# A change to a kernel

A Trainium2 kernel in raw Bass for eight cores. Each change is traced through the code before it is run; then its result is given, and at the end why.

## The inputs

From the reference program:

~~~python
kernel_name = 'mk_macaron_d1_jaxref_1024_57edb3'
def setup_inputs(seed: int = 0):
    np.random.seed(seed)
    _w = jnp.asarray
    def _L0_attn_setup():
        import jax, jax.numpy as jnp
        import numpy as np
        MAX_DIST = 8
        GUIDANCE_WEIGHT = 0.4
        EPS_MAG = 1e-06
        EPS_COS = 1e-08
        EPS_WSUM = 1e-08
        key = jax.random.key(seed)
        k1, k2 = jax.random.split(key)
        embeddings = jax.random.normal(k1, (4, 2048, 1024), dtype=jnp.float32)
        guidance_trajectories = jax.random.normal(k2, (512, 1024), dtype=jnp.float32)
        return {'embeddings': embeddings, 'guidance_trajectories': guidance_trajectories}
    _L0_attn_in = _L0_attn_setup()
    def _L0_ffn_setup():
        import jax, jax.numpy as jnp
        import numpy as np
        EPS = 1e-08
        def _ternary_linear(x, w):
            alpha = jnp.mean(jnp.abs(w))
            w_t = jnp.sign(w) * (jnp.abs(w) > 0.5 * alpha).astype(w.dtype)
            w_q = w + jax.lax.stop_gradient(w_t - w)
            d = x.shape[-1]
            rms = jnp.sqrt(jnp.sum(x * x, axis=-1, keepdims=True)) / jnp.sqrt(jnp.asarray(d, x.dtype))
            x_norm = x / (rms + EPS)
            return jnp.einsum('bsd,fd->bsf', x_norm, w_q)
        key = jax.random.key(seed)
        k1, k2, k3 = jax.random.split(key, 3)
        d_model, d_ff = (1024, 4096)
        B, S = (4, 4096)
        x = jax.random.normal(k1, (B, S, d_model), dtype=jnp.float32)
        w_up = jax.random.normal(k2, (d_ff, d_model), dtype=jnp.float32) * 0.02
        w_down = jax.random.normal(k3, (d_model, d_ff), dtype=jnp.float32) * 0.02
        return {'x': x, 'w_up': w_up, 'w_down': w_down}
    _L0_ffn_in = _L0_ffn_setup()
    _d = {
        "L0_attn_embeddings": _L0_attn_in["embeddings"],
        "L0_attn_guidance_trajectories": _L0_attn_in["guidance_trajectories"],
        "L0_ffn_w_up": _L0_ffn_in["w_up"],
        "L0_ffn_w_down": _L0_ffn_in["w_down"],
    }
    _x0 = _d["L0_attn_embeddings"]
    _d["L0_attn_embeddings"] = jax.random.normal(jax.random.fold_in(jax.random.key(seed), 1), (8, 4096, 1024), dtype=_x0.dtype)
    del _x0
    return _d
~~~

## The kernel

This version passes the check below.

~~~python
import numpy as np
import concourse.bass as bass
import concourse.mybir as mybir
from concourse.bass_utils import run_bass_kernel_spmd
F32 = mybir.dt.float32
BF16 = mybir.dt.bfloat16
FP8 = mybir.dt.float8e4
AF = mybir.ActivationFunctionType
ALU = mybir.AluOpType
AX = mybir.AxisListType
S, D, G, F = 4096, 1024, 512, 4096
NCORE = 8
B = 256
DT, FT, GT = D // 128, F // 128, G // 128
NP = FT // 2
NQ = DT // 2
def wait(e, sem, value):
    if value > 0:
        e.wait_ge(sem, value)
def build(T=S):
    NB = T // B
    nc = bass.Bass("TRN2", target_bir_lowering=False)
    x_hbm = nc.dram_tensor("xT", [D, T], F32, kind="ExternalInput").ap()
    out_hbm = nc.dram_tensor("out", [D, T], F32, kind="ExternalOutput").ap()
    guid_hbm = nc.dram_tensor("guid", [G, D], F32, kind="ExternalInput").ap()
    guidT_hbm = nc.dram_tensor("guidT", [D, G], F32, kind="ExternalInput").ap()
    wup_hbm = nc.dram_tensor("wupT", [D, F], F32, kind="ExternalInput").ap()
    wdn_hbm = nc.dram_tensor("wdnT", [F, D], F32, kind="ExternalInput").ap()
    x_blk = x_hbm.rearrange("(t p) n -> p t n", p=128)
    out_blk = out_hbm.rearrange("(t p) n -> p t n", p=128)
    wup_v = wup_hbm.rearrange("(t p) f -> p t f", p=128)
    wdn_v = wdn_hbm.rearrange("(t p) d -> p t d", p=128)
    ARENA = 212544
    base, _ = nc.bump_sbuf(ARENA)
    off = [0]
    offs = {}
    def sb(name, cols, dtype, at=None):
        nbytes = cols * mybir.dt.size(dtype)
        if at is None:
            off[0] = (off[0] + 31) // 32 * 32
            at = off[0]
            off[0] += nbytes
        offs[name] = at
        return nc.alloc_sbuf_tensor_at(name, [128, cols], dtype, offset=base + at).ap()
    def tiles(ap, n):
        return ap.rearrange("p (t n) -> p t n", t=n)
    w8u = tiles(sb("w8u", DT * F, FP8), DT)
    w8d = tiles(sb("w8d", FT * D, FP8), FT)
    gsTf = sb("gsT", DT * G, F32)
    gsT = tiles(gsTf, DT)
    gd = tiles(sb("gd", GT * D, F32), GT)
    xn_h = sb("xn_h", DT * B, BF16)
    xn_l = sb("xn_l", DT * B, BF16)
    g_h = tiles(sb("g_h", FT * B, BF16), FT)
    g_l = tiles(sb("g_l", FT * B, BF16), FT)
    X = [sb(f"X{i}", DT * B, F32) for i in range(2)]
    cb = sb("cb", DT * B, F32)
    sq = sb("sq", DT * B, F32)
    dl = sb("dl", DT * B, F32)
    QTf = sb("QT", GT * B, F32, at=offs["dl"])
    QT = tiles(QTf, GT)
    YW = B + 8
    lnf = sb("ln", DT * YW, F32)
    ln = tiles(lnf, DT)
    P = [sb(f"P{i}", G, F32) for i in range(2)]
    gsq = sb("gsq", DT * G, F32, at=offs["g_h"])
    acc = sb("acc", 2 * B, F32)
    sA = sb("sA", B, F32)
    sB = sb("sB", B, F32)
    g32 = [sb(f"g32_{i}", 2 * B, F32) for i in range(2)]
    tern = sb("tern", 4096, FP8, at=offs["g32_0"])
    fA = sb("fA", B, F32)
    fB = sb("fB", B, F32)
    sS = sb("sS", B, F32)
    mg = sb("mg", B, F32)
    t2w = sb("t2w", YW, F32)
    t2k = sb("t2k", 7, F32)
    al = sb("al", B, F32)
    iw = sb("iw", B, F32)
    ones = sb("ones", 128, F32)
    bandC = sb("bandC", 128, F32)
    bandC0 = sb("bandC0", 128, F32)
    bandP = sb("bandP", 8, F32)
    bcs = [sb(f"bcs{i}", 128, F32) for i in range(2)]
    bps = [sb(f"bps{i}", 8, F32) for i in range(2)]
    qc = sb("qc", GT * 7, F32)
    lnc = sb("lnc", DT, F32)
    yc = sb("yc", DT * 7, F32)
    j8 = sb("j8", 8, F32)
    s8 = sb("s8", 8, F32)
    eps5 = sb("eps5", 1, F32)
    tiny = sb("tiny", 1, F32)
    wsum = sb("wsum", 128, F32)
    thr = sb("thr", 4, F32)
    cols = {n: sb(n, 2, F32) for n in ("mgc", "t2c", "imc", "anc", "rc", "mx", "nb", "sm", "be")}
    assert off[0] <= ARENA, f"SBUF over budget: {off[0]}"
    STG = offs["gsT"]
    stage = [sb(f"stage{i}", 4096, F32, at=STG + 16384 * i) for i in range(8)]
    assert STG + 8 * 16384 <= offs["g32_0"]
    junk = sb("junk", 4096, BF16, at=offs["w8d"])
    bank = [nc.alloc_psum_tensor(f"bank{i}", [128, 512], F32).ap() for i in range(8)]
    M, O, ST, SIM, IB = bank[0:2], bank[2:4], bank[4], bank[5:7], bank[7]
    INF = [IB, SIM[0], SIM[1], IB]
    FIRST = 29
    def sem(name):
        return nc.alloc_semaphore(name)
    s_const, s_band = sem("constants_made"), sem("bands_masked")
    s_wu = [sem(f"wup_piece_{i}") for i in range(8)]
    s_wd = [sem(f"wdn_piece_{i}") for i in range(8)]
    s_guid, s_guidT = sem("guid_loaded"), sem("guidT_loaded")
    s_cb, s_res = sem("x_loaded_for_norm"), [sem(f"x_loaded_residual_{i}") for i in range(2)]
    s_out = [sem(f"out_stored_{i}") for i in range(2)]
    s_ramp, s_abs, s_absd = sem("ramps_scaled"), sem("wup_abs_sums"), sem("wdn_abs_sums")
    s_th, s_thp, s_tu, s_td = sem("threshold_steps"), sem("threshold_spread"), sem("wup_ternary"), sem("wdn_ternary")
    s_gsq, s_gt, s_gn, s_grt, s_gi, s_gs = (sem("guid_squares"), sem("guid_square_tree"), sem("guid_norms_pe"),
                                           sem("guid_norm_root"), sem("guid_inverse"), sem("guid_scaled"))
    s_mm1, s_mm2, s_ssq = sem("first_matmul_pair"), sem("second_matmul_pair"), sem("gelu_square_sums")
    s_gelu, s_gsqr, s_rt = sem("gelu_pair"), sem("gelu_squared_pair"), sem("gelu_rms_root")
    s_hi, s_lo, s_acc = sem("gelu_high_pair"), sem("gelu_low_pair"), sem("gelu_square_added")
    s_sc, s_evm, s_x = sem("out_scale_steps"), sem("out_scaled_pair"), sem("residual_added_pair")
    s_xn, s_xh, s_xl = sem("rows_normalised"), sem("rows_high"), sem("rows_low")
    s_t1, s_m1, s_c1, s_q1, s_u1, s_v1, s_r1, s_a1 = (
        sem("n1_row_tree"), sem("n1_mean_pe"), sem("n1_centred"), sem("n1_squared"), sem("n1_square_tree"),
        sem("n1_var_pe"), sem("n1_roots"), sem("n1_scale_steps"))
    s_t2, s_m2, s_c2, s_q2, s_u2, s_v2, s_r2, s_a2 = (
        sem("n2_row_tree"), sem("n2_mean_pe"), sem("n2_centred"), sem("n2_squared"), sem("n2_square_tree"),
        sem("n2_var_pe"), sem("n2_roots"), sem("n2_scale_steps"))
    s_ta, s_ma, s_ca, s_qa, s_ua, s_va, s_ra, s_aa = (
        sem("na_row_tree"), sem("na_mean_pe"), sem("na_centred"), sem("na_squared"), sem("na_square_tree"),
        sem("na_var_pe"), sem("na_root"), sem("na_scale"))
    s_ln, s_lnc, s_dl, s_dq, s_ud, s_mag = (sem("ln_rows"), sem("ln_carried"), sem("steps_taken"),
                                           sem("steps_squared"), sem("step_square_tree"), sem("magnitudes_pe"))
    s_mr, s_th2 = sem("magnitude_roots"), sem("magnitude_tanh")
    s_tk = sem("tanh_carried")
    s_al, s_cc, s_y, s_yc, s_u, s_iw = (sem("alpha_steps"), sem("column_steps"), sem("weighted_steps"),
                                        sem("weighted_carried"), sem("window_sums"), sem("weight_sums"))
    s_sim, s_mx, s_nb, s_exp, s_rs, s_be, s_bd = (sem("sims_tile"), sem("sims_max"), sem("sims_bias"), sem("exp_tile"),
                                                  sem("exp_inverse"), sem("beta"), sem("band_scaled"))
    s_qt, s_qe, s_qf, s_inf, s_ie, s_iv = (sem("q_tile"), sem("q_evacuated"), sem("q_carried"), sem("influence_pair"),
                                          sem("influence_steps"), sem("attention_added"))
    def f1(b):
        return 0 if b == 0 else 2 * b - 1
    def f2(b):
        return 2 * b + 2 if b < NB - 1 else 2 * NB - 1
    def pairs(x):
        return x.rearrange("p (t n) -> p t n", t=2)
    def wide(x, n):
        return x.unsqueeze(1).to_broadcast([128, n, B])
    def sync_prog(e):
        for g in range(8):
            e.dma_start(out=tiles(stage[g], DT), in_=wup_v[:, :, g * 512:(g + 1) * 512]).then_inc(s_wu[g], 16)
        for g in range(8):
            e.wait_ge(s_tu, 2 * g + 2)
            e.dma_start(out=tiles(stage[g], 4), in_=wdn_v[:, 4 * g:4 * g + 4, :]).then_inc(s_wd[g], 16)
        e.wait_ge(s_td, 16)
        e.dma_start(out=tiles(cb, DT), in_=x_blk[:, :, 0:B]).then_inc(s_cb, 16)
        e.dma_start(out=gsT, in_=guidT_hbm.rearrange("(t p) g -> p t g", p=128)).then_inc(s_guidT, 16)
        e.dma_start(out=gd, in_=guid_hbm.rearrange("(t p) d -> p t d", p=128)).then_inc(s_guid, 16)
        for i in range(-1, NB):
            if i + 1 < NB:
                b = i + 1
                if b >= 2:
                    e.wait_ge(s_out[b % 2], 16 * (b // 2))
                e.dma_start(out=tiles(X[b % 2], DT),
                            in_=x_blk[:, :, b * B:(b + 1) * B]).then_inc(s_res[b % 2], 16)
            if i + 2 < NB:
                b = i + 2
                e.wait_ge(s_xl, f1(b - 1) + 1)
                e.dma_start(out=tiles(cb, DT), in_=x_blk[:, :, b * B:(b + 1) * B]).then_inc(s_cb, 16)
            if i >= 0:
                e.wait_ge(s_x, 4 * f2(i) + 4)
                e.dma_start(out=out_blk[:, :, i * B:(i + 1) * B], in_=tiles(X[i % 2], DT)).then_inc(s_out[i % 2], 16)
        for k in range(2):
            e.wait_ge(s_out[k], 16 * ((NB + 1 - k) // 2))
    def gpsimd_prog(e):
        e.memset(ones, 1.0 / D).then_inc(s_const, 1)
        e.memset(eps5, 1e-5).then_inc(s_const, 1)
        e.memset(tiny, 1e-30).then_inc(s_const, 1)
        e.iota(bandC, pattern=[[-1, 128]], base=7, channel_multiplier=1,
               allow_small_or_imprecise_dtypes=True).then_inc(s_const, 1)
        e.iota(bandP, pattern=[[-1, 8]], base=-121, channel_multiplier=1,
               allow_small_or_imprecise_dtypes=True).then_inc(s_const, 1)
        e.iota(j8, pattern=[[0, 8]], base=-1, channel_multiplier=1,
               allow_small_or_imprecise_dtypes=True).then_inc(s_const, 1)
        e.iota(s8, pattern=[[1, 8]], base=-1, channel_multiplier=0,
               allow_small_or_imprecise_dtypes=True).then_inc(s_const, 1)
        e.wait_ge(s_ramp, 3)
        e.affine_select(out=bandC, in_=bandC, pattern=[[-1, 128]], compare_op=ALU.is_ge, fill=0.0,
                        base=7, channel_multiplier=1).then_inc(s_band, 1)
        e.wait_ge(s_band, 1)
        e.affine_select(out=bandC, in_=bandC, pattern=[[1, 128]], compare_op=ALU.is_ge, fill=0.0,
                        base=0, channel_multiplier=-1).then_inc(s_band, 1)
        e.wait_ge(s_ramp, 6)
        e.affine_select(out=bandP, in_=bandP, pattern=[[-1, 8]], compare_op=ALU.is_ge, fill=0.0,
                        base=-121, channel_multiplier=1).then_inc(s_band, 1)
        e.wait_ge(s_ramp, 11)
        e.affine_select(out=j8, in_=j8, pattern=[[0, 8]], compare_op=ALU.is_ge, fill=0.0,
                        base=-1, channel_multiplier=1).then_inc(s_band, 1)
        e.wait_ge(s_band, 4)
        e.affine_select(out=j8, in_=j8, pattern=[[1, 8]], compare_op=ALU.is_ge, fill=0.0,
                        base=0, channel_multiplier=-1).then_inc(s_band, 1)
        e.wait_ge(s_ramp, 12)
        e.affine_select(out=bandC0, in_=bandC0, pattern=[[0, 128]], compare_op=ALU.is_ge, fill=0.0,
                        base=-1, channel_multiplier=1).then_inc(s_band, 1)
    def vector_prog(e):
        n = 0
        for t, made in ((bandC, 4), (bandP, 5)):
            e.wait_ge(s_const, made)
            e.tensor_scalar_mul(t, t, 0.9).then_inc(s_ramp, 1)
            e.wait_ge(s_ramp, n + 1)
            e.tensor_scalar_mul(t, t, 1.0 / 7.0).then_inc(s_ramp, 1)
            e.wait_ge(s_ramp, n + 2)
            e.tensor_scalar_add(t, t, 0.1).then_inc(s_ramp, 1)
            n += 3
        e.wait_ge(s_const, 7)
        e.tensor_scalar_max(s8, s8, 1.0).then_inc(s_ramp, 1)
        e.wait_ge(s_ramp, 7)
        e.reciprocal(s8, s8).then_inc(s_ramp, 1)
        e.tensor_scalar_mul(j8, j8, 0.9).then_inc(s_ramp, 1)
        e.wait_ge(s_ramp, 9)
        e.tensor_mul(j8, j8, s8).then_inc(s_ramp, 1)
        e.wait_ge(s_ramp, 10)
        e.tensor_scalar_add(j8, j8, 0.1).then_inc(s_ramp, 1)
        e.wait_ge(s_band, 2)
        e.tensor_copy(bandC0, bandC).then_inc(s_ramp, 1)
        e.wait_ge(s_band, 6)
        e.tensor_copy(bandC0[:, 0:8], j8).then_inc(s_ramp, 1)
        def threshold(k, n):
            e.tensor_reduce(thr[:, 0:1], wsum[:, 64 * k:64 * k + 64], AX.X, ALU.add).then_inc(s_th, 1)
            e.wait_ge(s_thp, k + 1)
            e.tensor_scalar_mul(thr[:, 1:2], ST[:, 0:1], 0.5 * D / float(F * D)).then_inc(s_th, 1)
            e.wait_ge(s_th, n + 2)
            e.tensor_scalar_mul(thr[:, 2:3], thr[:, 1:2], -1.0).then_inc(s_th, 1)
            e.wait_ge(s_th, n + 3)
        def ternary(g, src, dst, done):
            wait(e, done, 2 * g)
            e.tensor_scalar(tern, src, thr[:, 2:3], None, ALU.is_lt, saturate=False).then_inc(done, 1)
            e.wait_ge(done, 2 * g + 1)
            n_t = dst.shape[1]
            e.scalar_tensor_tensor(dst, tiles(src, n_t), thr[:, 1:2], tiles(tern, n_t),
                                   ALU.is_gt, ALU.subtract, saturate=False).then_inc(done, 1)
        for g in range(8):
            e.wait_ge(s_wu[g], 16)
            e.tensor_reduce(wsum[:, 8 * g:8 * g + 8], tiles(stage[g], 8), AX.X, ALU.add,
                            apply_absolute_value=True).then_inc(s_abs, 1)
        e.wait_ge(s_abs, 8)
        threshold(0, 0)
        for g in range(8):
            ternary(g, stage[g], w8u[:, :, g * 512:(g + 1) * 512], s_tu)
        e.wait_ge(s_absd, 64)
        threshold(1, 3)
        for g in range(8):
            ternary(g, stage[g], w8d[:, 4 * g:4 * g + 4, :], s_td)
        def tree(dst, src, done, n):
            e.tensor_add(dst[:, 0:4 * B], src[:, 0:4 * B], src[:, 4 * B:8 * B]).then_inc(done, 1)
            e.wait_ge(done, n + 1)
            e.tensor_add(dst[:, 0:2 * B], dst[:, 0:2 * B], dst[:, 2 * B:4 * B]).then_inc(done, 1)
            e.wait_ge(done, n + 2)
            e.tensor_add(dst[:, 0:B], dst[:, 0:B], dst[:, B:2 * B]).then_inc(done, 1)
        def to_rows(f, c, scale, s_scale, v):
            e.wait_ge(s_scale, v)
            e.tensor_mul(tiles(c, DT), tiles(c, DT), wide(scale, DT)).then_inc(s_xn, 1)
            e.wait_ge(s_xn, f + 1)
            wait(e, s_mm1, 16 * f)
            e.tensor_copy(xn_h, c).then_inc(s_xh, 1)
            e.wait_ge(s_xh, f + 1)
            e.tensor_sub(xn_l, c, xn_h).then_inc(s_xl, 1)
        def rms_scale(a, b, s_root, s_a, n):
            e.wait_ge(s_root, n + 2)
            e.scalar_tensor_tensor(a, b, 1e-8, a, ALU.mult, ALU.add).then_inc(s_a, 1)
            e.wait_ge(s_a, n + 1)
            e.reciprocal(a, a).then_inc(s_a, 1)
        def ffn_pair(f, p):
            k = 16 * f + p
            g = g32[p % 2]
            e.wait_ge(s_gelu, k + 1)
            wait(e, s_mm2, 4 * f)
            gh = g_h[:, 2 * p:2 * p + 2, :]
            gl = g_l[:, 2 * p:2 * p + 2, :]
            e.tensor_copy(gh, pairs(g)).then_inc(s_hi, 1)
            e.wait_ge(s_hi, k + 1)
            e.tensor_sub(gl, pairs(g), gh).then_inc(s_lo, 1)
            e.wait_ge(s_gsqr, k + 1)
            if p == 0:
                wait(e, s_ssq, f)
                e.tensor_copy(acc, g).then_inc(s_acc, 1)
            else:
                e.wait_ge(s_acc, k)
                e.tensor_add(acc, acc, g).then_inc(s_acc, 1)
        def ffn_scale(f):
            e.wait_ge(s_rt, f + 1)
            wait(e, s_x, 4 * f)
            e.tensor_scalar_add(sS, sS, 2e-8).then_inc(s_sc, 1)
            e.wait_ge(s_sc, 2 * f + 1)
            e.reciprocal(sS, sS).then_inc(s_sc, 1)
        def ffn_out(f, q, x, res):
            e.wait_ge(s_mm2, 4 * f + q + 1)
            if q == 0:
                e.wait_ge(s_sc, 2 * f + 2)
                if res is not None:
                    e.wait_ge(*res)
            o = O[q % 2]
            e.tensor_mul(pairs(o), pairs(o), wide(sS, 2)).then_inc(s_evm, 1)
            e.wait_ge(s_evm, 4 * f + q + 1)
            xs = x[:, 2 * q * B:(2 * q + 2) * B]
            e.tensor_add(xs, o, xs).then_inc(s_x, 1)
        def n1_mean(b):
            e.wait_ge(s_cb, 16 * (b + 1))
            if b >= 2:
                e.wait_ge(s_u, 8 * (b - 1))
            if b == 2:
                e.wait_ge(s_ie, FIRST)
            wait(e, s_v1, b)
            tree(lnf, cb, s_t1, 3 * b)
        def n1_centre(b):
            e.wait_ge(s_m1, b + 1)
            m = (SIM[0] if b >= 2 else ST)[:, 0:B]
            e.tensor_sub(tiles(cb, DT), tiles(cb, DT), wide(m, DT)).then_inc(s_c1, 1)
        def n1_var(b):
            e.wait_ge(s_q1, b + 1)
            tree(lnf, lnf, s_u1, 3 * b)
        def n1_rows(b):
            rms_scale(fA, fB, s_r1, s_a1, 2 * b)
            to_rows(f1(b), cb, fA, s_a1, 2 * b + 2)
        def n2_mean(b):
            e.wait_ge(s_iv, 4 * b + 4)
            tree(sq, X[b % 2], s_t2, 3 * b)
        def n2_centre(b):
            e.wait_ge(s_m2, b + 1)
            e.wait_ge(s_inf, 4 * b + 4)
            e.tensor_sub(tiles(dl, DT), tiles(X[b % 2], DT), wide(ST[:, 0:B], DT)).then_inc(s_c2, 1)
        def n2_var(b):
            e.wait_ge(s_q2, b + 1)
            tree(sq, sq, s_u2, 3 * b)
        def n2_rows(b):
            rms_scale(sA, sB, s_r2, s_a2, 2 * b)
            to_rows(f2(b), dl, sA, s_a2, 2 * b + 2)
        def na_mean(b):
            e.wait_ge(s_x, 4 * f1(b) + 4)
            wait(e, s_v2, b)
            tree(sq, X[b % 2], s_ta, 3 * b)
        def na_centre(b):
            e.wait_ge(s_ma, b + 1)
            e.wait_ge(s_v1, min(b + 2, NB))
            e.tensor_sub(ln[:, :, 1:B + 1], tiles(X[b % 2], DT), wide(ST[:, 0:B], DT)).then_inc(s_ca, 1)
        def na_var(b):
            e.wait_ge(s_qa, b + 1)
            tree(sq, sq, s_ua, 3 * b)
        def na_rows(b):
            e.wait_ge(s_ra, b + 1)
            e.reciprocal(sB, sB).then_inc(s_aa, 1)
            e.wait_ge(s_aa, b + 1)
            e.tensor_mul(ln[:, :, 1:B + 1], ln[:, :, 1:B + 1], wide(sB, DT)).then_inc(s_ln, 1)
        def na_steps(b):
            e.wait_ge(s_ln, b + 1)
            before = lnc.unsqueeze(2) if b else ln[:, :, 1:2]
            e.tensor_copy(ln[:, :, 0:1], before).then_inc(s_lnc, 1)
            e.wait_ge(s_lnc, 2 * b + 1)
            e.tensor_copy(lnc.unsqueeze(2), ln[:, :, B:B + 1]).then_inc(s_lnc, 1)
            e.tensor_sub(tiles(dl, DT), ln[:, :, 1:B + 1], ln[:, :, 0:B]).then_inc(s_dl, 1)
        def na_mag(b):
            e.wait_ge(s_dq, b + 1)
            tree(sq, sq, s_ud, 3 * b)
        def at_alpha(b):
            e.wait_ge(s_mr, 2 * b + 1)
            e.reciprocal(al, mg).then_inc(s_al, 1)
            e.wait_ge(s_th2, 2 * b + 1)
            e.wait_ge(s_al, 3 * b + 1)
            e.tensor_mul(al, al, t2w[:, 7:B + 7]).then_inc(s_al, 1)
            e.wait_ge(s_al, 3 * b + 2)
            e.scalar_tensor_tensor(al, mg, 1e-6, al, ALU.is_gt, ALU.mult).then_inc(s_al, 1)
        def at_columns(b):
            c, n = cols, 6 * b
            e.wait_ge(s_mr, 2 * b + 2)
            e.reciprocal(c["imc"], c["mgc"]).then_inc(s_cc, 1)
            e.wait_ge(s_cc, n + 1)
            e.tensor_mul(c["anc"], c["mgc"], c["imc"]).then_inc(s_cc, 1)
            e.wait_ge(s_cc, n + 2)
            e.tensor_scalar(c["anc"], c["anc"], 1e-8, 0.5, ALU.max, ALU.mult).then_inc(s_cc, 1)
            e.wait_ge(s_cc, n + 3)
            e.reciprocal(c["anc"], c["anc"]).then_inc(s_cc, 1)
            e.wait_ge(s_cc, n + 4)
            e.tensor_mul(c["rc"], c["imc"], c["anc"]).then_inc(s_cc, 1)
            e.wait_ge(s_cc, n + 5)
            e.scalar_tensor_tensor(c["rc"], c["mgc"], 1e-6, c["rc"], ALU.is_gt, ALU.mult).then_inc(s_cc, 1)
        def at_max(b, k):
            t = 2 * b + k
            e.wait_ge(s_sim, t + 1)
            e.reduce_max(cols["mx"][:, k:k + 1], SIM[k], AX.X).then_inc(s_mx, 1)
            e.wait_ge(s_mx, t + 1)
            e.wait_ge(s_cc, 6 * b + 6)
            e.scalar_tensor_tensor(cols["nb"][:, k:k + 1], cols["rc"][:, k:k + 1], -1.0, cols["mx"][:, k:k + 1],
                                   ALU.mult, ALU.mult).then_inc(s_nb, 1)
        def at_beta(b, k):
            t = 2 * b + k
            sl = slice(k, k + 1)
            e.wait_ge(s_exp, t + 1)
            e.reciprocal(cols["sm"][:, sl], cols["sm"][:, sl]).then_inc(s_rs, 1)
            e.wait_ge(s_rs, t + 1)
            e.scalar_tensor_tensor(cols["be"][:, sl], cols["t2c"][:, sl], 0.4, cols["sm"][:, sl],
                                   ALU.mult, ALU.mult).then_inc(s_be, 1)
            e.wait_ge(s_be, t + 1)
            if t >= 2:
                e.wait_ge(s_qt, t - 1)
            e.tensor_scalar(bcs[k], bandC0 if t == 0 else bandC, cols["be"][:, sl], None, ALU.mult)
            e.tensor_scalar(bps[k], bandP, cols["be"][:, sl], None, ALU.mult).then_inc(s_bd, 1)
        def at_weighted(b):
            y = ln
            e.wait_ge(s_al, 3 * b + 3)
            e.tensor_mul(y[:, :, 7:B + 7], tiles(dl, DT), wide(al, DT)).then_inc(s_y, 1)
            if b:
                e.wait_ge(s_yc, 2 * b)
                e.tensor_copy(y[:, :, 0:7], tiles(yc, DT)).then_inc(s_yc, 1)
                e.wait_ge(s_tk, 2 * b)
                e.tensor_copy(t2w[:, 0:7], t2k).then_inc(s_tk, 1)
            else:
                e.memset(y[:, :, 0:7], 0.0).then_inc(s_yc, 1)
                e.memset(t2w[:, 0:7], 0.0).then_inc(s_tk, 1)
            e.wait_ge(s_y, b + 1)
            e.wait_ge(s_yc, 2 * b + 1)
            e.tensor_copy(tiles(yc, DT), y[:, :, B:B + 7]).then_inc(s_yc, 1)
        W = [0.1 + 0.9 * k / 7.0 for k in range(8)]
        def at_window(b, ks):
            y, u = ln, tiles(sq, DT)
            for k in ks:
                src = y[:, :, k:k + B]
                if k == 0:
                    e.wait_ge(s_yc, 2 * b + 2)
                    e.wait_ge(s_mag, b + 1)
                    e.tensor_scalar(u, src, 0.6 * W[0], None, ALU.mult).then_inc(s_u, 1)
                else:
                    e.wait_ge(s_u, 8 * b + k)
                    e.scalar_tensor_tensor(u, src, 0.6 * W[k], u, ALU.mult, ALU.add).then_inc(s_u, 1)
        def at_first_window():
            y, u = ln, tiles(sq, DT)
            e.wait_ge(s_u, 8)
            e.memset(u[:, :, 0:8], 0.0).then_inc(s_ie, 1)
            n = 1
            for p in range(1, 8):
                for j in range(1, p + 1):
                    c = 0.1 + 0.9 * (j - 1) / max(p - 1, 1)
                    e.wait_ge(s_ie, n)
                    e.scalar_tensor_tensor(u[:, :, p:p + 1], y[:, :, 7 + j:8 + j], 0.6 * c, u[:, :, p:p + 1],
                                           ALU.mult, ALU.add).then_inc(s_ie, 1)
                    n += 1
            return n
        NW = 10
        def at_weights(b):
            n = b * NW + (29 if b else 0)
            e.wait_ge(s_th2, 2 * b + 1)
            e.wait_ge(s_tk, 2 * b + 1)
            e.tensor_copy(t2k, t2w[:, B:B + 7]).then_inc(s_tk, 1)
            for k in range(8):
                src = t2w[:, k:k + B]
                if k == 0:
                    e.wait_ge(s_yc, 2 * b + 2)
                    wait(e, s_iv, 4 * b)
                    e.tensor_scalar(iw, src, W[0], None, ALU.mult).then_inc(s_iw, 1)
                else:
                    e.wait_ge(s_iw, n)
                    e.scalar_tensor_tensor(iw, src, W[k], iw, ALU.mult, ALU.add).then_inc(s_iw, 1)
                n += 1
            if b == 0:
                e.wait_ge(s_iw, n)
                e.memset(iw[:, 0:8], 0.0).then_inc(s_iw, 1)
                n += 1
                for p in range(1, 8):
                    for j in range(1, p + 1):
                        c = 0.1 + 0.9 * (j - 1) / max(p - 1, 1)
                        e.wait_ge(s_iw, n)
                        e.scalar_tensor_tensor(iw[:, p:p + 1], t2w[:, 7 + j:8 + j], c, iw[:, p:p + 1],
                                               ALU.mult, ALU.add).then_inc(s_iw, 1)
                        n += 1
            e.wait_ge(s_iw, n)
            e.tensor_scalar_max(iw, iw, 1e-8).then_inc(s_iw, 1)
            e.wait_ge(s_iw, n + 1)
            e.reciprocal(iw, iw).then_inc(s_iw, 1)
        def iw_done(b):
            return (b + 1) * NW + 29
        def q_carry(b):
            e.wait_ge(s_qe, 2 * b + 2)
            k = tiles(ST[:, 0:56], 2)
            if b:
                e.wait_ge(s_qf, 3 * b)
                e.tensor_add(QT[:, :, 0:7], QT[:, :, 0:7], tiles(qc, GT)).then_inc(s_qf, 1)
            else:
                e.tensor_copy(QT[:, :, 0:7], QT[:, :, 0:7]).then_inc(s_qf, 1)
            e.tensor_add(QT[:, :, 128:135], QT[:, :, 128:135], tiles(k[:, 0, :], GT)).then_inc(s_qf, 1)
            e.wait_ge(s_qf, 3 * b + 1)
            e.tensor_copy(qc, k[:, 1, :]).then_inc(s_qf, 1)
        def at_out(b, q):
            n = FIRST + 8 * b + 2 * q
            sl = slice(2 * q * B, (2 * q + 2) * B)
            e.wait_ge(s_inf, 4 * b + q + 1)
            if q == 0:
                e.wait_ge(s_u, 8 * b + 8)
                e.wait_ge(s_iw, iw_done(b))
                e.wait_ge(s_ie, FIRST)
            e.tensor_add(sq[:, sl], INF[q], sq[:, sl]).then_inc(s_ie, 1)
            e.wait_ge(s_ie, n + 1)
            e.tensor_mul(tiles(sq[:, sl], 2), tiles(sq[:, sl], 2), wide(iw, 2)).then_inc(s_ie, 1)
            e.wait_ge(s_ie, n + 2)
            e.tensor_add(X[b % 2][:, sl], X[b % 2][:, sl], sq[:, sl]).then_inc(s_iv, 1)
        e.wait_ge(s_td, 16)
        n1_mean(0)
        n1_centre(0)
        n1_var(0)
        n1_rows(0)
        e.wait_ge(s_gsq, 1)
        e.tensor_add(gsq[:, 0:2048], gsq[:, 0:2048], gsq[:, 2048:4096]).then_inc(s_gt, 1)
        e.wait_ge(s_gt, 1)
        e.tensor_add(gsq[:, 0:1024], gsq[:, 0:1024], gsq[:, 1024:2048]).then_inc(s_gt, 1)
        e.wait_ge(s_gt, 2)
        e.tensor_add(gsq[:, 0:512], gsq[:, 0:512], gsq[:, 512:1024]).then_inc(s_gt, 1)
        e.wait_ge(s_grt, 1)
        e.tensor_scalar_max(gsq[:, 512:1024], gsq[:, 512:1024], 1e-8).then_inc(s_gi, 1)
        e.wait_ge(s_gi, 1)
        e.reciprocal(gsq[:, 512:1024], gsq[:, 512:1024]).then_inc(s_gi, 1)
        e.wait_ge(s_gi, 2)
        e.tensor_mul(gsT, gsT, gsq[:, 512:1024].unsqueeze(1).to_broadcast([128, DT, G])).then_inc(s_gs, 1)
        for i in range(-1, NB):
            nx, n1 = i + 1 < NB, i + 2 < NB
            f = f1(i + 1)
            for p in range(NP):
                if nx:
                    ffn_pair(f, p)
                if i >= 0:
                    if p == 2:
                        q_carry(i)
                    if p in (5, 7, 9, 11):
                        at_out(i, (p - 5) // 2)
                    if p == 13:
                        n2_mean(i)
            if i >= 0:
                n2_centre(i)
            if n1:
                n1_mean(i + 2)
            if i >= 0:
                n2_var(i)
            if nx:
                b = i + 1
                ffn_scale(f)
                res = (s_res[b % 2], 16 * (b // 2 + 1))
                ffn_out(f, 0, X[b % 2], res)
            if n1:
                n1_centre(i + 2)
            if i >= 0:
                n2_rows(i)
            if nx:
                ffn_out(f, 1, X[b % 2], None)
            if n1:
                n1_var(i + 2)
            if nx:
                ffn_out(f, 2, X[b % 2], None)
                ffn_out(f, 3, X[b % 2], None)
            f = f2(i)
            for p in range(NP):
                if i >= 0:
                    ffn_pair(f, p)
                if nx:
                    if p == 0:
                        na_mean(i + 1)
                    if p == 3:
                        na_centre(i + 1)
                    if p == 6:
                        na_var(i + 1)
                    if p == 10:
                        na_rows(i + 1)
                    if p == 11:
                        na_steps(i + 1)
                    if p == 14:
                        na_mag(i + 1)
            if n1:
                n1_rows(i + 2)
            if i >= 0:
                ffn_scale(f)
                ffn_out(f, 0, X[i % 2], None)
            if nx:
                at_columns(i + 1)
                at_alpha(i + 1)
                at_weighted(i + 1)
                at_max(i + 1, 0)
                at_window(i + 1, (0, 1))
            if i >= 0:
                ffn_out(f, 1, X[i % 2], None)
            if nx:
                at_window(i + 1, (2, 3))
                at_beta(i + 1, 0)
                at_max(i + 1, 1)
                at_window(i + 1, (4, 5))
            if i >= 0:
                ffn_out(f, 2, X[i % 2], None)
            if nx:
                at_beta(i + 1, 1)
                at_window(i + 1, (6, 7))
                if i + 1 == 0:
                    at_first_window()
                at_weights(i + 1)
            if i >= 0:
                ffn_out(f, 3, X[i % 2], None)
    def scalar_prog(e):
        for g in range(8):
            e.wait_ge(s_wd[g], 16)
            for h in range(8):
                wait(e, s_absd, 8 * g + h - 7)
                e.activation(junk[:, 512 * h:512 * h + 512], stage[g][:, 512 * h:512 * h + 512], AF.Abs,
                             accum_out=wsum[:, 64 + 8 * g + h:65 + 8 * g + h]).then_inc(s_absd, 1)
        def square(dst, src, done):
            e.activation(dst, src, AF.Square).then_inc(done, 1)
        def roots(psum, s_pe, v, a, b, done):
            e.wait_ge(s_pe, v)
            e.activation(a, psum, AF.Sqrt, bias=tiny).then_inc(done, 1)
            e.activation(b, psum, AF.Sqrt, bias=eps5).then_inc(done, 1)
        def n1_square(b):
            e.wait_ge(s_c1, b + 1)
            square(lnf[:, 0:DT * B], cb, s_q1)
        def n1_roots(b):
            if b:
                e.wait_ge(s_a1, 2 * b)
                e.wait_ge(s_xn, f1(b - 1) + 1)
            roots((SIM[1] if b >= 2 else ST)[:, 0:B], s_v1, b + 1, fA, fB, s_r1)
        def ffn_pair(f, p):
            k = 16 * f + p
            e.wait_ge(s_mm1, k + 1)
            wait(e, s_acc, k - 1)
            e.activation(g32[p % 2], M[p % 2], AF.Gelu).then_inc(s_gelu, 1)
            e.wait_ge(s_gelu, k + 1)
            e.wait_ge(s_lo, k + 1)
            square(g32[p % 2], g32[p % 2], s_gsqr)
        def ffn_root(f):
            e.wait_ge(s_ssq, f + 1)
            wait(e, s_evm, 4 * f)
            e.activation(sS, IB[:, 0:B], AF.Sqrt, bias=tiny).then_inc(s_rt, 1)
        e.wait_ge(s_const, 7)
        n1_square(0)
        n1_roots(0)
        e.wait_ge(s_guidT, 16)
        square(gsq, gsTf, s_gsq)
        e.wait_ge(s_gn, 1)
        e.activation(gsq[:, 512:1024], IB, AF.Sqrt, bias=tiny, scale=float(D)).then_inc(s_grt, 1)
        for i in range(-1, NB):
            nx, n1 = i + 1 < NB, i + 2 < NB
            f = f1(i + 1)
            for p in range(NP):
                if nx:
                    ffn_pair(f, p)
                if i >= 0 and p == 2:
                    for k in range(2):
                        e.wait_ge(s_qt, 2 * i + k + 1)
                        e.copy(QT[:, :, 128 * k:128 * k + 128], tiles(SIM[k], GT)).then_inc(s_qe, 1)
            if i >= 0:
                e.wait_ge(s_c2, i + 1)
                square(sq, dl, s_q2)
            if nx:
                ffn_root(f)
            if i >= 0:
                if i >= 1:
                    e.wait_ge(s_xn, f2(i - 1) + 1)
                e.wait_ge(s_ln, i + 1)
                roots(ST[:, 0:B], s_v2, i + 1, sA, sB, s_r2)
            if n1:
                n1_square(i + 2)
                n1_roots(i + 2)
            f = f2(i)
            for p in range(NP):
                if i >= 0:
                    ffn_pair(f, p)
                if nx:
                    b = i + 1
                    if p == 5:
                        e.wait_ge(s_ca, b + 1)
                        e.activation(tiles(sq, DT), ln[:, :, 1:B + 1], AF.Square).then_inc(s_qa, 1)
                    if p == 9:
                        e.wait_ge(s_va, b + 1)
                        wait(e, s_a2, 2 * b)
                        e.activation(sB, ST[:, 0:B], AF.Sqrt, bias=eps5).then_inc(s_ra, 1)
                    if p == 13:
                        e.wait_ge(s_dl, b + 1)
                        square(sq, dl, s_dq)
            if i >= 0:
                ffn_root(f)
            if nx:
                b = i + 1
                e.wait_ge(s_mag, b + 1)
                wait(e, s_al, 3 * b)
                e.activation(mg, ST[:, 0:B], AF.Sqrt, bias=tiny, scale=float(D)).then_inc(s_mr, 1)
                wait(e, s_nb, 2 * b)
                e.activation(cols["mgc"], ST[:, B:B + 2], AF.Sqrt, bias=tiny, scale=float(D)).then_inc(s_mr, 1)
                e.wait_ge(s_mr, 2 * b + 2)
                if b:
                    e.wait_ge(s_iw, iw_kept(b))
                e.activation(t2w[:, 7:B + 7], mg, AF.Tanh, scale=2.0).then_inc(s_th2, 1)
                wait(e, s_be, 2 * b)
                e.activation(cols["t2c"], cols["mgc"], AF.Tanh, scale=2.0).then_inc(s_th2, 1)
                for k in range(2):
                    t = 2 * b + k
                    e.wait_ge(s_nb, t + 1)
                    e.wait_ge(s_sim, t + 1)
                    wait(e, s_qt, t - 1)
                    e.activation(P[k], SIM[k], AF.Exp, scale=cols["rc"][:, k:k + 1], bias=cols["nb"][:, k:k + 1],
                                 accum_out=cols["sm"][:, k:k + 1]).then_inc(s_exp, 1)
    def iw_kept(b):
        return b * 10 + 29
    def tensor_prog(e):
        def spread(out, src, done):
            e.matmul(out, ones, src, start=True, stop=True).then_inc(done, 1)
        e.wait_ge(s_const, 1)
        e.wait_ge(s_th, 1)
        spread(ST[:, 0:1], thr[:, 0:1], s_thp)
        e.wait_ge(s_th, 4)
        spread(ST[:, 0:1], thr[:, 0:1], s_thp)
        e.wait_ge(s_th, 6)
        def n1_mean(b):
            e.wait_ge(s_t1, 3 * b + 3)
            if b >= 2:
                e.wait_ge(s_ie, FIRST + 8 * (b - 2) + 3)
            else:
                wait(e, s_r1, 2 * b)
            spread((SIM[0] if b >= 2 else ST)[:, 0:B], lnf[:, 0:B], s_m1)
        def n1_var(b):
            e.wait_ge(s_u1, 3 * b + 3)
            if b >= 2:
                e.wait_ge(s_ie, FIRST + 8 * (b - 2) + 5)
            spread((SIM[1] if b >= 2 else ST)[:, 0:B], lnf[:, 0:B], s_v1)
        def ffn_pair(f, p):
            k = 16 * f + p
            if p == 0:
                e.wait_ge(s_xl, f + 1)
            wait(e, s_gelu, k - 1)
            for h in range(2):
                ft = 2 * p + h
                out = M[p % 2][:, h * B:(h + 1) * B]
                for t in range(DT):
                    w = w8u[:, t, ft * 128:(ft + 1) * 128]
                    e.matmul(out, w, xn_h[:, t * B:(t + 1) * B], start=(t == 0), stop=False)
                    inst = e.matmul(out, w, xn_l[:, t * B:(t + 1) * B], start=False, stop=(t == DT - 1))
            inst.then_inc(s_mm1, 1)
        def ffn_quarter(f, q):
            wait(e, s_x, 4 * f + q - 1)
            for h in range(2):
                t = 2 * q + h
                out = O[q % 2][:, h * B:(h + 1) * B]
                for ft in range(FT):
                    if q == 0 and h == 0:
                        if ft == 0:
                            e.wait_ge(s_lo, 16 * f + 12)
                        elif ft >= 24 and ft % 2 == 0:
                            e.wait_ge(s_lo, 16 * f + ft // 2 + 1)
                    w = w8d[:, ft, t * 128:(t + 1) * 128]
                    e.matmul(out, w, g_h[:, ft, :], start=(ft == 0), stop=False)
                    inst = e.matmul(out, w, g_l[:, ft, :], start=False, stop=(ft == FT - 1))
                if q == 0 and h == 0:
                    e.wait_ge(s_acc, 16 * f + 16)
                    if f:
                        e.wait_ge(s_rt, f)
                    if f % 2:
                        e.wait_ge(s_ie, FIRST + 8 * (f // 2) + 7)
                    e.matmul(IB[:, 0:B], ones, acc[:, 0:B], start=True, stop=False)
                    e.matmul(IB[:, 0:B], ones, acc[:, B:2 * B], start=False, stop=True).then_inc(s_ssq, 1)
            inst.then_inc(s_mm2, 1)
        def sims(b, k):
            e.wait_ge(s_dl, b + 1)
            if b == 0:
                e.wait_ge(s_gs, 1)
            if b:
                e.wait_ge(s_ie, FIRST + 8 * (b - 1) + 5)
            if b + 1 < NB:
                if b >= 1:
                    e.wait_ge(s_c1, b + 2)
                    e.wait_ge(s_r1, 2 * b + 4)
            for t in range(DT):
                inst = e.matmul(SIM[k], dl[:, t * B + k * 128:t * B + k * 128 + 128], gsT[:, t, :],
                                start=(t == 0), stop=(t == DT - 1))
            inst.then_inc(s_sim, 1)
        def q_tile(b, k):
            e.wait_ge(s_bd, 2 * b + k + 1)
            e.wait_ge(s_exp, 2 * b + k + 1)
            if k == 0:
                e.wait_ge(s_mr, 2 * b + 2)
                wait(e, s_qf, 3 * b)
            for gt in range(GT):
                w = P[k][:, gt * 128:(gt + 1) * 128]
                e.matmul(SIM[k][:, gt * 128:(gt + 1) * 128], w, bcs[k], start=True, stop=True)
                inst = e.matmul(ST[:, 28 * k + 7 * gt:28 * k + 7 * gt + 7], w, bps[k][:, 0:7], start=True, stop=True)
            inst.then_inc(s_qt, 1)
        def influence(b, q):
            if q == 0:
                e.wait_ge(s_qf, 3 * b + 3)
                e.wait_ge(s_guid, 16)
                e.wait_ge(s_rt, 2 * b + 1)
            if q == 3:
                e.wait_ge(s_ie, FIRST + 8 * b + 1)
            for h in range(2):
                t = 2 * q + h
                for gt in range(GT):
                    inst = e.matmul(INF[q][:, h * B:(h + 1) * B], gd[:, gt, t * 128:(t + 1) * 128], QT[:, gt, :],
                                    start=(gt == 0), stop=(gt == GT - 1))
            inst.then_inc(s_inf, 1)
        n1_mean(0)
        n1_var(0)
        e.wait_ge(s_gt, 3)
        spread(IB, gsq[:, 0:512], s_gn)
        e.wait_ge(s_grt, 1)
        for i in range(-1, NB):
            nx, n1 = i + 1 < NB, i + 2 < NB
            f = f1(i + 1)
            for p in range(NP):
                if nx:
                    ffn_pair(f, p)
                if i >= 0:
                    if p == 1:
                        q_tile(i, 0)
                        q_tile(i, 1)
                    if p in (4, 6, 8, 10):
                        influence(i, (p - 4) // 2)
            if i >= 0:
                e.wait_ge(s_t2, 3 * i + 3)
                e.wait_ge(s_qf, 3 * i + 3)
                spread(ST[:, 0:B], sq[:, 0:B], s_m2)
            if nx:
                ffn_quarter(f, 0)
            if n1:
                n1_mean(i + 2)
            if i >= 0:
                e.wait_ge(s_u2, 3 * i + 3)
                e.wait_ge(s_c2, i + 1)
                spread(ST[:, 0:B], sq[:, 0:B], s_v2)
            if nx:
                ffn_quarter(f, 1)
                ffn_quarter(f, 2)
            if n1:
                n1_var(i + 2)
            if nx:
                ffn_quarter(f, 3)
            f = f2(i)
            for p in range(NP):
                if i >= 0:
                    ffn_pair(f, p)
                if nx:
                    b = i + 1
                    if p == 2:
                        e.wait_ge(s_ta, 3 * b + 3)
                        wait(e, s_r2, 2 * b)
                        if b < 2:
                            e.wait_ge(s_r1, 2 * min(b + 2, NB))
                        spread(ST[:, 0:B], sq[:, 0:B], s_ma)
                    if p == 8:
                        e.wait_ge(s_ua, 3 * b + 3)
                        e.wait_ge(s_ca, b + 1)
                        spread(ST[:, 0:B], sq[:, 0:B], s_va)
            if i >= 0:
                ffn_quarter(f, 0)
            if nx:
                b = i + 1
                e.wait_ge(s_ud, 3 * b + 3)
                e.wait_ge(s_ra, b + 1)
                e.matmul(ST[:, 0:B], ones, sq[:, 0:B], start=True, stop=True)
                e.matmul(ST[:, B:B + 1], sq[:, 0:128], ones[:, 0:1], start=True, stop=True)
                e.matmul(ST[:, B + 1:B + 2], sq[:, 128:256], ones[:, 0:1], start=True,
                         stop=True).then_inc(s_mag, 1)
                sims(i + 1, 0)
            if i >= 0:
                ffn_quarter(f, 1)
            if nx:
                sims(i + 1, 1)
            if i >= 0:
                ffn_quarter(f, 2)
                ffn_quarter(f, 3)
    with nc.Block() as block:
        block.sync(sync_prog)
        block.gpsimd(gpsimd_prog)
        block.scalar(scalar_prog)
        block.vector(vector_prog)
        block.tensor(tensor_prog)
    return nc
def kernel(L0_attn_embeddings, L0_attn_guidance_trajectories, L0_ffn_w_up,
           L0_ffn_w_down):
    x = np.asarray(L0_attn_embeddings, dtype=np.float32)
    guid = np.ascontiguousarray(np.asarray(L0_attn_guidance_trajectories, dtype=np.float32))
    wup = np.asarray(L0_ffn_w_up, dtype=np.float32)
    wdn = np.asarray(L0_ffn_w_down, dtype=np.float32)
    nc = build(S)
    shared = {"guid": guid, "guidT": np.ascontiguousarray(guid.T), "wupT": np.ascontiguousarray(wup.T),
              "wdnT": np.ascontiguousarray(wdn.T)}
    in_maps = [{"xT": np.ascontiguousarray(x[b].T), **shared} for b in range(NCORE)]
    res = run_bass_kernel_spmd(nc, in_maps, core_ids=list(range(NCORE)))
    return np.stack([np.ascontiguousarray(res.results[b]["out"].T) for b in range(NCORE)], axis=0)
~~~

## The check

Each version is built for the chip and then run in the instruction-level simulator with its race detector on. The run must end, and the outputs must be finite and agree with the reference within bounds. A version can fail by a data race, a semaphore race, a deadlock, NaN or inf, wrong values, a read of memory that it has not written, or a refusal by the build. The simulator fills memory that was never written with NaN and refuses most reads of bytes that still belong to an earlier tile. The race detector takes semaphore waits and drains, with what follows from them, as order. Queue order serves between TensorE's matmuls and transposes, except in the row-tile case below; on another engine it does not order a compute instruction's write after an earlier compute instruction's read, whatever the distance. It also counts as data races, when nothing orders them, two engines on one PSUM bank and 32-partition quadrant, reads included; two matmuls from different row tiles of one tiling mode into one bank and quadrant; and two Pool instructions in which different Q7 cores both read or both write the same 16 partitions, the cores being counted from each operand's start partition. A wait on an engine's compute instruction covers its earlier compute instructions. Most reads of SBUF or PSUM bytes last written under another tensor's name are refused, padding included.

## Change 1, to the kernel above

~~~diff
--- before.py
+++ after.py
@@ -78,11 +78,10 @@
     al = sb("al", B, F32)
     iw = sb("iw", B, F32)
     ones = sb("ones", 128, F32)
-    bandC = sb("bandC", 128, F32)
-    bandC0 = sb("bandC0", 128, F32)
-    bandP = sb("bandP", 8, F32)
-    bcs = [sb(f"bcs{i}", 128, F32) for i in range(2)]
-    bps = [sb(f"bps{i}", 8, F32) for i in range(2)]
+    band = sb("band", 136, F32)
+    bandC, bandP = band[:, 0:128], band[:, 128:136]
+    band0 = sb("band0", 136, F32)
+    bs = [sb(f"bs{i}", 136, F32) for i in range(2)]
     qc = sb("qc", GT * 7, F32)
     lnc = sb("lnc", DT, F32)
     yc = sb("yc", DT * 7, F32)
@@ -100,6 +99,7 @@
     junk = sb("junk", 4096, BF16, at=offs["w8d"])
     bank = [nc.alloc_psum_tensor(f"bank{i}", [128, 512], F32).ap() for i in range(8)]
     M, O, ST, SIM, IB = bank[0:2], bank[2:4], bank[4], bank[5:7], bank[7]
+    NC = 135
     INF = [IB, SIM[0], SIM[1], IB]
     FIRST = 29
     def sem(name):
@@ -200,7 +200,7 @@
         e.affine_select(out=j8, in_=j8, pattern=[[1, 8]], compare_op=ALU.is_ge, fill=0.0,
                         base=0, channel_multiplier=-1).then_inc(s_band, 1)
         e.wait_ge(s_ramp, 12)
-        e.affine_select(out=bandC0, in_=bandC0, pattern=[[0, 128]], compare_op=ALU.is_ge, fill=0.0,
+        e.affine_select(out=band0, in_=band0, pattern=[[0, 136]], compare_op=ALU.is_ge, fill=0.0,
                         base=-1, channel_multiplier=1).then_inc(s_band, 1)
     def vector_prog(e):
         n = 0
@@ -221,10 +221,10 @@
         e.tensor_mul(j8, j8, s8).then_inc(s_ramp, 1)
         e.wait_ge(s_ramp, 10)
         e.tensor_scalar_add(j8, j8, 0.1).then_inc(s_ramp, 1)
-        e.wait_ge(s_band, 2)
-        e.tensor_copy(bandC0, bandC).then_inc(s_ramp, 1)
+        e.wait_ge(s_band, 3)
+        e.tensor_copy(band0, band).then_inc(s_ramp, 1)
         e.wait_ge(s_band, 6)
-        e.tensor_copy(bandC0[:, 0:8], j8).then_inc(s_ramp, 1)
+        e.tensor_copy(band0[:, 0:8], j8).then_inc(s_ramp, 1)
         def threshold(k, n):
             e.tensor_reduce(thr[:, 0:1], wsum[:, 64 * k:64 * k + 64], AX.X, ALU.add).then_inc(s_th, 1)
             e.wait_ge(s_thp, k + 1)
@@ -402,8 +402,7 @@
             e.wait_ge(s_be, t + 1)
             if t >= 2:
                 e.wait_ge(s_qt, t - 1)
-            e.tensor_scalar(bcs[k], bandC0 if t == 0 else bandC, cols["be"][:, sl], None, ALU.mult)
-            e.tensor_scalar(bps[k], bandP, cols["be"][:, sl], None, ALU.mult).then_inc(s_bd, 1)
+            e.tensor_scalar(bs[k], band0 if t == 0 else band, cols["be"][:, sl], None, ALU.mult).then_inc(s_bd, 1)
         def at_weighted(b):
             y = ln
             e.wait_ge(s_al, 3 * b + 3)
@@ -479,15 +478,18 @@
             return (b + 1) * NW + 29
         def q_carry(b):
             e.wait_ge(s_qe, 2 * b + 2)
-            k = tiles(ST[:, 0:56], 2)
+            near = [tiles(SIM[k][:, 0:3 * NC], 3)[:, :, 128:135] for k in range(2)]
+            last = [ST[:, k * NC + 128:k * NC + 135] for k in range(2)]
             if b:
                 e.wait_ge(s_qf, 3 * b)
                 e.tensor_add(QT[:, :, 0:7], QT[:, :, 0:7], tiles(qc, GT)).then_inc(s_qf, 1)
             else:
                 e.tensor_copy(QT[:, :, 0:7], QT[:, :, 0:7]).then_inc(s_qf, 1)
-            e.tensor_add(QT[:, :, 128:135], QT[:, :, 128:135], tiles(k[:, 0, :], GT)).then_inc(s_qf, 1)
+            e.tensor_add(QT[:, 0:3, 128:135], QT[:, 0:3, 128:135], near[0])
+            e.tensor_add(QT[:, 3, 128:135], QT[:, 3, 128:135], last[0]).then_inc(s_qf, 1)
             e.wait_ge(s_qf, 3 * b + 1)
-            e.tensor_copy(qc, k[:, 1, :]).then_inc(s_qf, 1)
+            e.tensor_copy(tiles(qc, GT)[:, 0:3, :], near[1])
+            e.tensor_copy(qc[:, 21:28], last[1]).then_inc(s_qf, 1)
         def at_out(b, q):
             n = FIRST + 8 * b + 2 * q
             sl = slice(2 * q * B, (2 * q + 2) * B)
@@ -647,7 +649,8 @@
                 if i >= 0 and p == 2:
                     for k in range(2):
                         e.wait_ge(s_qt, 2 * i + k + 1)
-                        e.copy(QT[:, :, 128 * k:128 * k + 128], tiles(SIM[k], GT)).then_inc(s_qe, 1)
+                        e.copy(QT[:, 0:3, 128 * k:128 * k + 128], tiles(SIM[k][:, 0:3 * NC], 3)[:, :, 0:128])
+                        e.copy(QT[:, 3, 128 * k:128 * k + 128], ST[:, k * NC:k * NC + 128]).then_inc(s_qe, 1)
             if i >= 0:
                 e.wait_ge(s_c2, i + 1)
                 square(sq, dl, s_q2)
@@ -779,9 +782,8 @@
                 e.wait_ge(s_mr, 2 * b + 2)
                 wait(e, s_qf, 3 * b)
             for gt in range(GT):
-                w = P[k][:, gt * 128:(gt + 1) * 128]
-                e.matmul(SIM[k][:, gt * 128:(gt + 1) * 128], w, bcs[k], start=True, stop=True)
-                inst = e.matmul(ST[:, 28 * k + 7 * gt:28 * k + 7 * gt + 7], w, bps[k][:, 0:7], start=True, stop=True)
+                out = SIM[k][:, gt * NC:(gt + 1) * NC] if gt < 3 else ST[:, k * NC:(k + 1) * NC]
+                inst = e.matmul(out, P[k][:, gt * 128:(gt + 1) * 128], bs[k][:, 0:NC], start=True, stop=True)
             inst.then_inc(s_qt, 1)
         def influence(b, q):
             if q == 0:
~~~

### Trace

1. The hunks, in order.
 - `bandC`, `bandP` become slices of `band` (136 columns); `bandC0` becomes `band0`; `bcs`, `bps` become `bs` (136 columns each).
 - `NC = 135`.
 - The last Pool `affine_select` runs over `band0`, 136 columns.
 - The vector copy into `band0` waits for `s_band` 3 instead of 2; the `j8` copy targets `band0[:, 0:8]`.
 - `at_beta`: one `tensor_scalar` into `bs[k]` replaces two.
 - `q_carry`: reads `SIM[k]` columns 128:135 of three tiles and `ST[:, k*135+128 : k*135+135]`; each of two operations is split in two.
 - Scalar `p == 2`: each copy is split into one from `SIM[k]` and one from `ST`.
 - `q_tile`: four matmuls of 135 columns, three into `SIM[k]` and the fourth into `ST`.

2. Setup of `band`. Is every byte written, under this name, before the copy? Iota fills 0:128 (`s_const` 4) and 128:136 (`s_const` 5). The ramps on `bandC` take `s_ramp` 1 to 3, those on `bandP` 4 to 6. Pool increments `s_band` 1, 2 on `bandC` and 3 on `bandP` after `s_ramp` 6. The copy waits for `s_band` 3, so all 136 columns are final.

3. Can the setup counts deadlock? `s8` gives `s_ramp` 7, 8; `j8` gives 9, 10, 11; the copy gives 12; the `j8` copy 13. Pool reaches `s_band` 4 after `s_ramp` 11, then 5, and 6 after `s_ramp` 12. Vector's `s_band` 3 needs only `s_ramp` 6, and its `s_band` 6 follows its own increment to 12. No cycle.

4. Values in `band0`. `base=-1, channel_multiplier=1` zeroes row 0 in all 136 columns. In `bandP` row 0 is already zero, since `p - 121` is negative there, so the previous column is the same for t = 0. Columns 0:8 are then overwritten by `j8`, as before. The values agree.

5. `at_beta` reuse. For t >= 2, `e.wait_ge(s_qt, t - 1)` covers `q_tile` t - 2, the last reader of `bs[k]`. `q_tile` waits for `s_bd` 2b + k + 1, one increment per call. Closed by that wait.

6. Shapes and banks in `q_tile`. `SIM[k]` receives columns 0:135, 135:270, 270:405, and `ST` receives 0:135 (k = 0) and 135:270 (k = 1). All lie in one 512-column fp32 bank, and offsets are multiples of 4 bytes. Each matmul is its own group with `start=True`, which clears bits and not data (the Trainium skill, PSUM), so earlier columns survive. P's four tiles map to gt 0..3 in `QT`. The moving operand `bs[k][:, 0:135]` is a contiguous SBUF slice.

7. Who still holds `ST` when `q_tile(b, 0)` starts? `s_mr` 2b + 2 covers the magnitude roots, and `s_qf` 3b the previous carry. `SIM[k]` was last read by Exp, covered by `s_exp`.

8. `q_carry` order. `s_qe` 2b + 2 covers all four scalar copies, since a wait on an engine's compute instruction covers its earlier compute instructions. Vector's adds go to disjoint gt planes. `s_qf` 3b + 1 covers the add that read the old `qc` before it is rewritten. `s_qf` 3b + 3 covers both `qc` copies, so `influence` into `SIM` and the mean spread into `ST` come after all these reads.

9. The moved read. ScalarE formerly read only `SIM[k]` here; now it reads `ST[:, 0:128]` for k = 0 after
 `e.wait_ge(s_qt, 2 * i + k + 1)`.
 TensorE meanwhile runs `q_tile(i, 1)`, whose gt = 3 writes `ST[:, 135:270]`: the same bank, all four quadrants. Disjoint columns do not help, because the Trainium skill on PSUM says that engines on one bank and quadrant collide even at different addresses. Does anything order the two?

10. Trip i = 0 (nx true). On TensorE, `q_tile(0, 0)` and `q_tile(0, 1)` follow `ffn_pair(f, 1)` at p = 1, and `ffn_pair(f, 2)` follows them. On ScalarE at p = 2, `ffn_pair(f, 2)` comes first and waits for `s_mm1` 16f + 3, which is incremented by TensorE's `ffn_pair(f, 2)`, issued after both `q_tile`s. Matmuls complete in program order, so both `q_tile`s are done before the copies. With f = f1(1) = 1 the wait is `s_mm1` 19. Here the collision is closed by a neighbour.

11. Middle trip i = 7: nx is true and f = f1(8) = 15, so the wait is `s_mm1` 243. The same order holds, and so for every i up to 14.

12. Last trip, i = 15, with NB = 16. `nx` is `16 < 16`, false. Neither engine runs the first-loop `ffn_pair`. ScalarE reaches p = 2 directly from the Exp of block 15 at the end of trip 14, waits for `s_qt` 31, copies `SIM[0]`, then copies `ST[:, 0:128]`. TensorE issues `q_tile(15, 0)`, whose last matmul raises `s_qt` to 31, and then `q_tile(15, 1)`, whose waits are `s_bd` 32 and `s_exp` 32.

13. Could those two waits order the matmul after the copy? `s_exp` 32 is ScalarE's Exp, which precedes the copies. `s_bd` 32 comes from vector's `at_beta(15, 1)`, which waits on `s_exp` 32, `s_be` 32 and `s_qt` 30, all before the copies. `s_qe` is not awaited by TensorE here. In the other direction, `s_qt` 31 covers only `q_tile(15, 0)`; 32 is awaited only before the k = 1 copies, after the k = 0 `ST` copy has been issued. So the ScalarE read of `ST` and TensorE's fourth matmul of `q_tile(15, 1)` have no order.

14. The rest of the last trip: k = 1 reads come after `s_qt` 32, with no later `ST` write until `s_qf` 48. Only the k = 0 copy is exposed. The version before had vector read `ST` after `s_qe` 32, so it had no such overlap.

15. Weighing. Setup, values, counts and capacity hold, and blocks 0 to 14 are ordered by the gelu pair's `s_mm1` wait. Block 15 loses that wait and leaves two engines in bank `ST` unordered, on every schedule by semaphore order. The forecast is a data race: a PSUM bank conflict in the last block's q evacuation.

Verdict before the run: it fails with a data race (chance of passing: 4 in 100).

### Result

The version failed with a data race.

~~~text
PsumBankConflict: PSUM bank conflict (core 0): Activation READ(bank4) and the earlier PE WRITE(bank4) both use PSUM bank 4, partitions 0-31, and nothing orders them: the earlier instruction is PE instruction #32815 and engine Activation is only synchronized with PE instructions through #32811.
Prior Instruction I-46884 :  PE Matmult out=[dt.float32@bank4_set+135:[[512, 128], [1, 135]]] in=[dt.float32@bs1_79_set:[[136, 128], [1, 135]], dt.float32@P1_59_set+384:[[512, 128], [1, 128]]] start_tensor_calc=True stop_tensor_calc=True tile_size=(128, 128) tile_position=(0, 0)  update:S[q_tile]++1
Current Instruction I-4153 : ACT TensorCopy out=[dt.float32@QT_56_set+768:[[1024, 128], [1, 128]]] in=[dt.float32@bank4_set:[[512, 128], [1, 128]]]  update:S[q_evacuated]++1
  F
~~~

## Trying a fix

Step 13 found this. bank4 is `ST`: PE #32815 is the fourth matmul of `q_tile(15, 1)`, writing columns from 135, and #32811 ends `q_tile(15, 0)`, all that `s_qt` 31 covers. Both scalar passes need `s_qt` 32, awaited before the first copy.

~~~diff
--- before.py
+++ after.py
@@ -649,5 +649,5 @@
                 if i >= 0 and p == 2:
                     for k in range(2):
-                        e.wait_ge(s_qt, 2 * i + k + 1)
+                        e.wait_ge(s_qt, 2 * i + 2)
                         e.copy(QT[:, 0:3, 128 * k:128 * k + 128], tiles(SIM[k][:, 0:3 * NC], 3)[:, :, 0:128])
                         e.copy(QT[:, 3, 128 * k:128 * k + 128], ST[:, k * NC:k * NC + 128]).then_inc(s_qe, 1)
~~~

Every copy out of `SIM` and `ST` now follows both `q_tile` calls of its block, and TensorE's next `ST` write waits for `s_qf` 3b + 3. No deadlock arises: `q_tile(i, 1)` needs only `s_bd` and `s_exp` 2i + 2, both raised before these copies. No count or space changes. The remaining risk is a fault in the split `q_carry` that the first stop hid, though its waits and column ranges hold up. Chance of passing: 93 in 100.

The patched version passed the check.

The pass confirms that awaiting `s_qt` 2i + 2 orders both `ST` copies after both `q_tile` calls; the patched version was not run on a chip. The fault is cured and the four-matmul merge is kept. The k = 0 copy from `SIM[0]` did not need the later wait: in block 15 its overlap with `q_tile(15, 1)` is given up, while up to block 14 the `s_mm1` wait already excluded it.

## Why change 1 failed

The rule comes from the check: two engines on one PSUM bank and quadrant need an order, even on disjoint columns. Up to i = 14 the scalar `ffn_pair(f, 2)` gave it. Before the change, ScalarE did not read `ST` here; vector did, after both `q_tile` calls. A run on a chip would be harmed if the two overlap: the Trainium skill's PSUM page reports an error and mostly wrong data for the reader.

The trace in hindsight. The forecast was right. Steps 9 to 13 decided it and hold: the shared `ST` bank, the `s_mm1` wait that protects trips 0 to 14, and its absence at i = 15. The matmul count agrees that the last trip is the exposed one: 31 feed-forwards of 1026, 975 for blocks 0 to 14, 23 for block 15 and 3 in setup make 32807 before `q_tile(15, 0)`, and each `q_tile` adds four. The trace named no second fault, and the run of the patched version showed none. Its closed points on `band0`, `bs` and `q_carry` stand in the patched version.

To carry over. When a change moves one slice of a result into a PSUM bank that two steps share, check that something orders the first step's reader on another engine and the second step's write, in either direction. Recheck the last trip, where a conditional block that supplied the order may be skipped.
